# A change to a kernel

A Trainium2 kernel in raw Bass. Each change is traced through the code before it is run; then its result is given, and at the end why.

## The inputs

From the reference program:

~~~python
kernel_name = 'mk_xattn_seq_d1_seqx_r8_e6c2ed'
_drawn_inputs = setup_inputs
def setup_inputs(seed: int=0):
    np.random.seed(seed)
    _w = jnp.asarray
    def _rec_inputs():
        import jax
        import jax.numpy as jnp
        _rk = jax.random.key(seed)
        x = -0.0002928 + 1 * jax.random.normal(jax.random.fold_in(_rk, 1), (16, 100, 128), jnp.float32)
        _lenS = 100 - jax.random.randint(jax.random.fold_in(_rk, 7), (16,), 0, max(1, 100 // 4) + 1, jnp.int32)
        _lenS2 = 1444 - jax.random.randint(jax.random.fold_in(_rk, 8), (16,), 0, max(1, 1444 // 4) + 1, jnp.int32)
        _ctx_1024P = jax.random.normal(jax.random.fold_in(_rk, 11), (16, 16, 128), jnp.float32)
        _ctx_1024c = jax.random.dirichlet(jax.random.fold_in(_rk, 511), 0.3 * jnp.ones((16,), jnp.float32), (16, 1444))
        _ctx_1024t = jnp.einsum('bsk,bkd->bsd', _ctx_1024c, _ctx_1024P)
        _ctx_1024t = _ctx_1024t * jax.lax.rsqrt(jnp.mean(jnp.square(_ctx_1024t)) + 1e-12) * 0.953939
        ctx_1024 = -1.39393e-06 + 0.999914 * (_ctx_1024t + 0.3 * jax.random.normal(jax.random.fold_in(_rk, 611), (16, 1444, 128), jnp.float32))
        return (x, ctx_1024)
    x, ctx_1024 = _rec_inputs()
    def _L0_xattn_setup():
        import jax, jax.numpy as jnp
        import numpy as np
        B, L, D_E = (2, 256, 128)
        H, D_Q = (16, 64)
        EPS = 1e-05
        key = jax.random.key(seed)
        ks = jax.random.split(key, 12)
        s_in = 1.0 / np.sqrt(D_E)
        s_mid = 1.0 / np.sqrt(H * D_Q)
        return {'pre_q': jax.random.normal(ks[0], (B, L, D_E), jnp.float32), 'pre_k': jax.random.normal(ks[1], (B, L, D_E), jnp.float32), 'Wq': jax.random.normal(ks[2], (D_E, H * D_Q), jnp.float32) * s_in, 'bq': jnp.zeros((H * D_Q,), jnp.float32), 'Wk': jax.random.normal(ks[3], (D_E, H * D_Q), jnp.float32) * s_in, 'bk': jnp.zeros((H * D_Q,), jnp.float32), 'Wv': jax.random.normal(ks[4], (D_E, H * D_Q), jnp.float32) * s_in, 'bv': jnp.zeros((H * D_Q,), jnp.float32), 'Wo': jax.random.normal(ks[5], (H * D_Q, D_E), jnp.float32) * s_mid, 'bo': jnp.zeros((D_E,), jnp.float32), 'gamma': jnp.ones((D_E,), jnp.float32), 'beta': jnp.zeros((D_E,), jnp.float32)}
    _L0_xattn_all = _L0_xattn_setup()
    _L0_xattn_in = {k: v for k, v in _L0_xattn_all.items() if k in ('Wq', 'bq', 'Wk', 'bk', 'Wv', 'bv', 'Wo', 'bo', 'gamma', 'beta')}
    del _L0_xattn_all
    return {'x': x, 'ctx_1024': ctx_1024, 'L0_xattn_Wq': _L0_xattn_in['Wq'], 'L0_xattn_bq': _L0_xattn_in['bq'], 'L0_xattn_Wk': _L0_xattn_in['Wk'], 'L0_xattn_bk': _L0_xattn_in['bk'], 'L0_xattn_Wv': _L0_xattn_in['Wv'], 'L0_xattn_bv': _L0_xattn_in['bv'], 'L0_xattn_Wo': _L0_xattn_in['Wo'], 'L0_xattn_bo': _L0_xattn_in['bo'], 'L0_xattn_gamma': _L0_xattn_in['gamma'], 'L0_xattn_beta': _L0_xattn_in['beta']}
def setup_inputs(seed=0):
    import zlib
    import numpy as np
    out = dict(_drawn_inputs(seed))
    spreads = {'L0_xattn_bq': (0.0, 0.417),
     'L0_xattn_bk': (0.0, 0.8),
     'L0_xattn_bv': (0.0, 0.1),
     'L0_xattn_bo': (0.0, 0.1),
     'L0_xattn_gamma': (1.0, 0.2),
     'L0_xattn_beta': (0.0, 0.1)}
    factors = {}
    for name, (base, spread) in spreads.items():
        noise = np.random.default_rng([zlib.crc32(name.encode()), seed]).standard_normal(out[name].shape)
        drawn = base * np.exp(spread * noise) if base else spread * noise
        out[name] = jnp.asarray(drawn.astype(out[name].dtype))
    for name, factor in factors.items():
        out[name] = (out[name] * factor).astype(out[name].dtype)
    return out
~~~

## The kernel

This version passes the check below. Parts that the changes do not touch are left out, as marked.

~~~python
from contextlib import ExitStack
import concourse.bass as bass
from concourse import mybir
ALU = mybir.AluOpType
ACT = mybir.ActivationFunctionType
AX = mybir.AxisListType
F32 = mybir.dt.float32
F32R = mybir.dt.float32r
F16 = mybir.dt.float16
P = 128
HEAD_DIM = 64
EPS = 1e-5
RMAX = bass.bass_isa.ReduceOp.max
C_RANGE = 2.0 ** 14
P_RANGE = 2.0 ** 14
C_LEAST = 1e-30
UNROLL = 2
def cross_attention_kernel(nc, x, ctx_in, Wq, bq, Wk, bk, Wv, bv, Wo, bo, gamma, beta, out):
    B, QL, D = x.shape
    KL = ctx_in.shape[1]
    H = Wq.shape[1] // HEAD_DIM
    D_H = H * HEAD_DIM
    PAIRS = H // 2
    ROWS = H * QL
    KT = -(-KL // P)
    KTAIL = KL - (KT - 1) * P
    NBLK = -(-ROWS // P)
    ROW0 = [min(P * j, ROWS - P) for j in range(NBLK)]
    NEW_ROWS = [P] * (NBLK - 1) + [ROWS - P * (NBLK - 1)]
    KEYW = 482
    KEYCUT = [0, KEYW, KL - KEYW]
    TWICE = 3 * KEYW - KL
    LAG = 4
    TG = 4
    NT = KT // TG
    HG = 4
    NG = H // HG
    SLOTS = UNROLL * NBLK
    TURNS = B // UNROLL
    CT_AT = 0
    FIN_AT = LAG
    G_AT = FIN_AT + NG
    ROWS_AT = G_AT
    NORM_AT = ROWS_AT + 2
    CMAX_AT = 1
    SCALE_AT = CMAX_AT + NT + 1
    CHI_AT = SCALE_AT + 1
    LOAD_AT = 2
    STORE_AT = NBLK - 1
    with ExitStack() as es:
        def sb(name, shape, dt=F32):
            return es.enter_context(nc.sbuf_tensor(name, shape, dt))
        def sem(name):
            return es.enter_context(nc.semaphore(name))
# ... lines 55 to 59 left out
        bv_sb = sb("bv_sb", [P, PAIRS])
        bv_wide = sb("bv_wide", [P, PAIRS, P])
# ... lines 62 to 71 left out
        c_raw = sb("c_raw", [P, 2, KT, D])
        c_hl = sb("c_hl", [P, 2, KT, 2 * D], F16)
        c_max = sb("c_max", [P, 4])
# ... lines 75 to 80 left out
        g_raw = sb("g_raw", [P, H, QL])
        g_hi = sb("g_hi", [P, 2, ROWS], F32R)
        g_lo = sb("g_lo", [P, 2, ROWS], F32R)
# ... lines 84 to 104 left out
        ps = es.enter_context(nc.psum_tensor("ps", [P, 8, 512], F32))
        O_BANK, JOB_BANK = 6, 7
        s_w = [sem(f"w_loaded{i}") for i in range(3)]
        s_small = sem("small_loaded")
        s_x = [sem(f"x_loaded{i}") for i in range(2)]
        s_c = [sem(f"context_loaded{i}") for i in range(2)]
# ... lines 111 to 114 left out
        s_bvw = sem("bv_spread")
        s_part = sem("hi_part_ready")
        s_am = sem("context_group_max")
        s_cm = sem("context_partition_max")
        s_ca = sem("context_max")
# ... lines 120 to 125 left out
        s_eva = sem("prologue_bank_emptied_by_scalar")
        s_xres = sem("residual_ready")
        s_bq = sem("bq_loaded")
        s_bqz = sem("bq_blocks_zeroed")
        s_bqb = sem("bq_in_blocks")
        s_g0 = sem("first_queries_split")
        s_chl = sem("context_split")
        s_cth = sem("context_t_hi_ready")
        s_cts = sem("context_t_split")
        s_gs = sem("g_split")
# ... lines 136 to 148 left out
        s_gv = sem("queries_copied")
# ... lines 150 to 160 left out
        XG = 4
        J_X = 4
        J_C = J_X + 1
        J_A = J_C + NT
        J_B = J_A + NG
        J_G = J_B + 1
        J_V = J_G + NG
        J_R = J_V + 2
        J_M = J_R + 1
        J_XR = J_M + NG
        N_XR = B // XG - 1
        FREE = [NBLK - 1, NBLK + CT_AT + NT, 2 * NBLK - 1]
        ONCE = {0: J_V, 1: J_V + 1, CT_AT + NT: J_R}
        ONCE.update({FIN_AT + g: J_M + g for g in range(NG)})
        ONCE.update({FREE[g]: J_XR + g for g in range(N_XR)})
        N_SMALL = 5
        BY_SCALAR = [1, 3, J_A + 1, J_A + 3, J_V, J_V + 1, J_R, J_M, J_M + 1]
        BY_VECTOR = [k for k in range(J_XR + N_XR) if k not in BY_SCALAR]
        WARM_UP = 20
        def job_bank(k):
            if k >= J_V + 2:
                return ps[:, JOB_BANK, :]
            return ps[:, O_BANK if k >= J_V else 3 if k == J_V - 1 else k % 8, :]
        SCALE = float(HEAD_DIM) ** -0.5
        def every_other(g):
            first = g // 2 * 2 * HG + g % 2
            return slice(first, first + 2 * HG - 1, 2)
        def context_landed(b, par):
            return 32 * (b // UNROLL + 1) if isinstance(b, int) else 16 * (b - par) + 32
        def exists(k, slot, first, last):
            return (slot >= k or not first) and (slot - k < SLOTS or not last)
        def places(last):
            return range(SLOTS + (LAG if last else 0))
        def halves(t, slot):
            return 16 * (t * SLOTS // 2 + slot // 2 + 1) if isinstance(t, int) else 8 * SLOTS * t + 16 * (slot // 2 + 1)
        def batch_of(t, slot):
            return t * UNROLL + slot // NBLK
        def buffer_of(slot):
            j = slot % NBLK
            return j if j < 4 else (j - 4) % 3
        def previous(t, slot):
            return (t, slot) if slot >= 0 else (t - 1, slot + SLOTS)
        def emptied(eng, k):
            if k in BY_VECTOR:
                eng.wait_ge(s_evd, BY_VECTOR.index(k) + 1)
            else:
                eng.wait_ge(s_eva, BY_SCALAR.index(k) + 1)
        def wait_apart(eng, counter, value):
            eng.wait_ge(counter, value)
            if not isinstance(value, int):
                eng.sem_inc(s_idle, 1)
        block = es.enter_context(nc.Block())
        def turns(eng, step):
            step(0, True, False)
            with eng.Fori(1, TURNS - 1) as t:
                step(t, False, False)
            step(TURNS - 1, False, True)
        @block.sync
        def _(sp):
            def load_context(b, par):
                whole = ctx_in[bass.ds(b, 1), 0:(KT - 1) * P, :].rearrange("o (t p) d -> p (o t) d", p=P)
                tail = ctx_in[bass.ds(b, 1), (KT - 1) * P:KL, :].rearrange("o p d -> p o d")
                sp.dma_start(c_raw[:, par, 0:KT - 1, :], whole).then_inc(s_c[par], 16)
                sp.dma_start(c_raw[0:KTAIL, par, KT - 1:KT, :], tail).then_inc(s_c[par], 16)
            sp.sem_inc(s_out[1], 16)
            sp.dma_start(w_raw[0][:, :], Wq).then_inc(s_w[0], 16)
            sp.dma_start(x_sb[:, 0:XG, :], x[0:XG, :, :].rearrange("b q d -> q b d")).then_inc(s_x[0], 16)
            sp.wait_ge(s_zero, 1)
            load_context(0, 0)
            sp.dma_start(w_raw[2][:, :], Wv).then_inc(s_w[2], 16)
            sp.dma_start(wo_sb[:, :, :], Wo.rearrange("(c p) o -> p c o", p=P)).then_inc(s_small, 16)
            sp.dma_start(x_sb[:, XG:B, :], x[XG:B, :, :].rearrange("b q d -> q b d")).then_inc(s_x[1], 16)
            load_context(1, 1)
            def transpose_parts(n, slot, parts, out, s_ready, s_done, has_older):
                par = slot % 2
                wait_apart(sp, s_ready, n + 1)
                if has_older:
                    wait_apart(sp, s_pv, n - 1)
                sp.dma_start_transpose(out[:, par, :, :], parts[:, par, :]).then_inc(s_done[par], 16)
            def step(t, first, last):
                b_next = [t * UNROLL + u + UNROLL if first or last else sp.snap(t * UNROLL + u + UNROLL)
                          for u in range(UNROLL)]
                b_done = [t * UNROLL + u - 1 if first or last else sp.snap(t * UNROLL + u - 1)
                          for u in range(UNROLL)]
                for slot in places(last):
                    n, j, u = t * SLOTS + slot, slot % NBLK, slot // NBLK
                    b = t * UNROLL + u
                    if exists(2, slot, first, last):
                        transpose_parts(n - 2, (slot - 2) % SLOTS, p_lo, pt_lo, s_lo, s_tl, not first or slot > 3)
                    if exists(1, slot, first, last):
                        transpose_parts(n - 1, (slot - 1) % SLOTS, p_hi, pt_hi, s_hi, s_th, not first or slot > 2)
                    if j == LOAD_AT and slot < SLOTS and not last:
                        wait_apart(sp, s_chl, b + 1)
                        if first and u == 0:
                            sp.wait_ge(s_fill, J_C + NT)
                        else:
                            wait_apart(sp, s_ctj, NT * b)
                        load_context(b_next[u], u)
                    if j == STORE_AT and slot < SLOTS and not (first and u == 0):
                        wait_apart(sp, s_y, b + 1)
                        sp.dma_start(out[bass.ds(b_done[u], 1), :, :].rearrange("o q d -> q o d"),
                                     y[:, (u + 1) % 2:(u + 1) % 2 + 1, :]).then_inc(s_out[(u + 1) % 2], 16)
            turns(sp, step)
            sp.wait_ge(s_y, B + 1)
            sp.dma_start(out[B - 1, :, :], y[:, (B - 1) % 2, :]).then_inc(s_out[(B - 1) % 2], 16)
            sp.wait_ge(s_out[0], 16 * TURNS)
            sp.wait_ge(s_out[1], 16 * (TURNS + 1))
        @block.tensor
        def _(pe):
            def take(k):
                before = {J_V - 1: J_A + 3, J_V + 1: J_V, J_M: J_R}.get(k, k - 1 if J_M < k < J_XR else k - 8)
                if 0 <= before and not J_V <= k <= J_V and k != J_R and k < J_XR:
                    emptied(pe, before)
                return job_bank(k)
            def half_rows(h):
                return slice(HEAD_DIM * (h % 2), HEAD_DIM * (h % 2) + HEAD_DIM)
            def transpose_context(bank, par, g):
                for c in range(TG):
                    mm = pe.transpose(bank[:, c * P:(c + 1) * P], c_raw[:, par, TG * g + c, :], ident[:, :])
                return mm
            def project_queries(bank, b, g):
                for c in range(HG):
                    mm = pe.matmul(bank[:, c * QL:(c + 1) * QL], a_sb[:, HG * g + c, :],
                                   xT[:, bass.ds(b, 1), :].rearrange("p o q -> p (o q)"), start=True, stop=True)
                return mm
            def project_out(bank, par, heads):
                for h in heads:
                    mm = pe.matmul(bank[0:QL, 0:P], o_t[:, par, h * QL:(h + 1) * QL], m_sb[:, h, :],
                                   start=(h == 0), stop=(h == H - 1), skip_group_check=True)
                return mm
            def transpose_weights(i, half, k):
                bank = take(k)
                pe.wait_ge(s_w[i], 16)
                for c in range(4):
                    col = (4 * half + c) * P
                    mm = pe.transpose(bank[:, c * P:(c + 1) * P], w_raw[i][:, col:col + P], ident[:, :])
                mm.then_inc(s_fill, 1)
            def transpose_x(g, k):
                bank = take(k)
                for c in range(XG):
                    mm = pe.transpose(bank[:, c * QL:(c + 1) * QL], x_sb[:, XG * g + c, :], ident[0:QL, 0:QL])
                mm.then_inc(s_fill, 1)
            def head_products(lhs, rhs, g, k):
                bank = take(k)
                for c, h in enumerate(range(H)[every_other(g)]):
                    mm = pe.matmul(bank[:, c * P:(c + 1) * P], lhs[half_rows(h), h // 2, :],
                                   rhs[half_rows(h), h // 2, :], start=True, stop=True)
                mm.then_inc(s_fill, 1)
# ... lines 309 to 330 left out
            for g in range(NG):
                for k in range(J_A, J_A + 2 * (g // 2) + 2):
                    emptied(pe, k)
                project_queries(take(J_G + g), 0, g).then_inc(s_fill, 1)
            def bias_rows(k):
                bank = take(k)
                pe.wait_ge(s_small, 16 * N_SMALL)
                pe.wait_ge(s_const, 1)
                pe.wait_ge(s_bvw, 1)
                for c in range(PAIRS):
                    pe.matmul(bank[:, 0:P], bv_wide[:, c, :], wo_sb[:, c, :], start=(c == 0), stop=False)
                pe.matmul(bank[:, 0:P], ones_row[:, :], rows_sb[:, 0, :], start=False, stop=True)
                pe.matmul(bank[:, P:2 * P], ones_row[:, :], rows_sb[:, 1, :], start=True, stop=True)
                pe.matmul(bank[:, 2 * P:3 * P], ones_row[:, :], rows_sb[:, 2, :], start=True,
                          stop=True).then_inc(s_fill, 1)
            def once(k):
                if k == J_V:
                    emptied(pe, J_G + 1)
                if k < J_R:
                    transpose_weights(2, k - J_V, k)
                elif k == J_R:
                    pe.wait_ge(s_cts, NT)
                    bias_rows(k)
                elif k < J_XR:
                    for v in range(J_V, J_R):
                        emptied(pe, v)
                    head_products(w_t[2], wo_sb, k - J_M, k)
                else:
                    pe.wait_ge(s_x[1], 16)
                    if k == J_XR + 1:
                        pe.wait_ge(s_cts, 2 * NT)
                    else:
                        pe.wait_ge(s_gv, NG * (1 if k == J_XR else 2))
                    transpose_x(k - J_XR + 1, k)
            def scores(n, slot, has_older):
                par, row, bank = slot // NBLK, ROW0[slot % NBLK], 3 * (slot % 2)
                gh, gl = g_hi[:, par, row:row + P], g_lo[:, par, row:row + P]
                if has_older:
                    pe.wait_ge(s_exp, 2 * n - 2)
                for k in range(3):
                    a, e = KEYCUT[k], KEYCUT[k] + KEYW
                    o = ps[:, bank + k, 0:KEYW]
                    pe.matmul(o, gh, ct_hi[:, par, a:e], start=True, stop=False)
                    pe.matmul(o, gh, ct_lo[:, par, a:e], start=False, stop=False)
                    mm = pe.matmul(o, gl, ct_hi[:, par, a:e], start=False, stop=True)
                mm.then_inc(s_sc, 1)
            def weigh(n, t, slot, is_first):
                par, par_c = slot % 2, slot // NBLK
                new = NEW_ROWS[slot % NBLK]
                out_t = ps[:, O_BANK, 0:new]
                if not is_first:
                    pe.wait_ge(s_ot, n)
                if slot % NBLK == 0:
                    pe.wait_ge(s_chl, batch_of(t, slot) + 1)
                pe.wait_ge(s_th[par], halves(t, slot))
                for i in range(KT):
                    for part in range(2):
                        pe.matmul(out_t, c_hl[:, par_c, i, part * D:(part + 1) * D], pt_hi[:, par, i, P - new:P],
                                  start=(i == 0 and part == 0), stop=False)
                pe.wait_ge(s_tl[par], halves(t, slot))
                for i in range(KT):
                    mm = pe.matmul(out_t, c_hl[:, par_c, i, 0:D], pt_lo[:, par, i, P - new:P], start=False,
                                   stop=(i == KT - 1))
                mm.then_inc(s_pv, 1)
            def step(t, first, last):
                for slot in places(last):
                    n, j, u = t * SLOTS + slot, slot % NBLK, slot // NBLK
                    b = t * UNROLL + u
                    if exists(0, slot, first, last):
                        if j == 0 and not (first and u == 0):
                            pe.wait_ge(s_cts, NT * b)
                            pe.wait_ge(s_gs, b + 1)
                        if first and slot == 1:
                            for k in (J_V - 1, J_B, J_G):
                                emptied(pe, k)
                        if first and u == 0:
                            g = (ROW0[j] + P - 1) // (HG * QL)
                            pe.wait_ge(s_g0 if g < NG - 1 else s_gs, g + 1 if g < NG - 1 else 1)
                        scores(n, slot, not first or slot > 1)
                    if first and slot == LAG:
                        emptied(pe, J_R - 1)
                    if exists(LAG, slot, first, last):
                        weigh(n - LAG, *previous(t, slot - LAG), first and slot == LAG)
                    if slot >= SLOTS:
# ... lines 415 to 418 left out
                    ahead, behind = not (last and u == UNROLL - 1), not (first and u == 0)
                    if CT_AT <= j < CT_AT + NT and ahead:
                        if j == CT_AT:
                            emptied(pe, J_G + 2 if first and u == 0 else J_XR if first else J_XR + N_XR - 1)
                            pe.wait_ge(s_c[(u + 1) % 2], 32 * (t + 1 + u))
                        else:
                            pe.wait_ge(s_cts, NT * b + j - CT_AT)
                        transpose_context(bank, (u + 1) % 2, j - CT_AT).then_inc(s_ctj, 1)
                    elif FIN_AT <= j < G_AT and behind:
                        if j == FIN_AT:
                            if first:
                                for k in range(J_M, J_XR + 2):
                                    emptied(pe, k)
                            if ahead:
                                pe.wait_ge(s_cts, NT * (b + 1))
                            pe.wait_ge(s_ot, NBLK * b)
                        mm = project_out(bank, (u + 1) % 2, range(HG * (j - FIN_AT), HG * (j - FIN_AT + 1)))
                        if j == G_AT - 1:
                            mm.then_inc(s_fin, 1)
                    elif G_AT <= j < G_AT + NG and ahead:
                        if j > G_AT:
                            pe.wait_ge(s_gv, NG * b + j - G_AT)
                        elif behind:
                            pe.wait_ge(s_z, b)
                        else:
                            emptied(pe, J_XR - 1)
                        project_queries(bank, b + 1, j - G_AT).then_inc(s_gj, 1)
            pe.wait_ge(s_evd, BY_VECTOR.index(J_C + NT - 1) + 1)
            turns(pe, step)
            pe.wait_ge(s_ot, NBLK * B)
            project_out(ps[:, JOB_BANK, :], (B - 1) % 2, range(H)).then_inc(s_fin, 1)
        def empty_prologue(eng, jobs, s_done, copy, scaled):
            for k in jobs:
                eng.wait_ge(s_fill, k + 1)
                bank = job_bank(k)
                if k < J_X:
                    last = copy(w_t[k // 2][:, 4 * (k % 2):4 * (k % 2) + 4, :], split(bank, 4, P))
                elif k == J_X:
                    last = copy(xT[:, 0:XG, :], split(bank, XG, QL))
                elif k < J_B:
                    last = scaled(a_sb[:, every_other(k - J_A), :], split(bank, HG, P), SCALE)
                elif k == J_B:
                    last = scaled(gb_sb[:, :], bank[:, 0:H], SCALE)
                elif k < J_R:
                    last = copy(w_t[2][:, 4 * (k - J_V):4 * (k - J_V) + 4, :], split(bank, 4, P))
                elif k == J_R:
                    last = copy(rows_b[:, :, :], split(bank, 3, P))
                elif k < J_XR:
                    last = scaled(m_sb[:, every_other(k - J_M), :], split(bank, HG, P), 1.0 / P_RANGE)
                else:
                    g = k - J_XR + 1
                    last = copy(xT[:, XG * g:XG * g + XG, :], split(bank, XG, QL))
                last.then_inc(s_done, 1)
        def split(bank, n, w):
            return bank[:, 0:n * w].rearrange("p (n w) -> p n w", w=w)
        @block.vector
        def _(dve):
            def add_bias(g, bank):
                heads = slice(HG * g, HG * g + HG)
                return dve.tensor_tensor(g_raw[:, heads, :], split(bank, HG, QL),
                                         gb_sb[:, heads].unsqueeze(2).to_broadcast([P, HG, QL]), ALU.add)
            def context_t_lo(par, g, bank):
                a, e = TG * P * g, min(TG * P * (g + 1), KL)
                return dve.tensor_tensor(ct_lo[:, par, a:e], bank[:, 0:e - a], ct_hi[:, par, a:e].bitcast(F32),
                                         ALU.subtract)
# ... lines 484 to 488 left out
            scaled = lambda o, i, by: dve.tensor_scalar(o, i, by, None, ALU.mult)
            def empty(*jobs):
                empty_prologue(dve, jobs, s_evd, dve.tensor_copy, scaled)
            empty(0, 2)
            dve.wait_ge(s_bqz, 1)
            dve.wait_ge(s_bq, 16)
            dve.tensor_copy(bq_blk[0:HEAD_DIM, :, 0], bq_sb[0:HEAD_DIM, :])
            dve.tensor_copy(bq_blk[HEAD_DIM:P, :, 1], bq_sb[HEAD_DIM:P, :]).then_inc(s_bqb, 1)
            empty(J_X)
            for g in range(NT):
                dve.wait_ge(s_cth, g + 1)
                context_t_lo(0, g, job_bank(J_C + g)).then_inc(s_evd, 1)
            empty(J_A, J_A + 2, J_B)
            emptied(dve, J_B)
            def first_bias(g):
                dve.wait_ge(s_fill, J_G + g + 1)
                add_bias(g, job_bank(J_G + g)).then_inc(s_evd, 1)
            def first_lo(g):
                cols = slice(HG * QL * g, HG * QL * (g + 1))
                dve.wait_ge(s_part, g + 1)
                dve.tensor_tensor(g_lo[:, 0, cols], g_raw[:, HG * g:HG * g + HG, :].rearrange("p h q -> p (h q)"),
                                  g_hi[:, 0, cols].bitcast(F32),
                                  ALU.subtract).then_inc(s_g0 if g < NG - 1 else s_gs, 1)
            first_bias(0)
            first_bias(1)
            first_lo(0)
            first_bias(2)
            first_bias(3)
            first_lo(1)
            def row_max(n, slot):
                bank = 3 * (slot % 2)
                dve.wait_ge(s_sc, n + 1)
                dve.tensor_reduce(nmax[:, slot:slot + 1], ps[:, bank:bank + 3, 0:KEYW], AX.XY, ALU.max,
                                  negate=True).then_inc(s_nm, 1)
            def lo_part(n, t, slot, has_older):
                par = slot % 2
                dve.wait_ge(s_hi, n + 1)
                if has_older:
                    dve.wait_ge(s_tl[par], halves(t, slot) - 16)
                dve.scalar_tensor_tensor(out=p_lo[:, par, 0:KL], in0=p32[:, buffer_of(slot), :], scalar=rinv[:, slot:slot + 1],
                                         in1=p_hi[:, par, 0:KL], op0=ALU.mult, op1=ALU.subtract).then_inc(s_lo, 1)
            def row_inverse(n, slot):
                dve.wait_ge(s_exp, 2 * n + 2)
                dve.tensor_scalar(rsum[:, slot:slot + 1], psums[:, slot, 0:1], psums[:, slot, 1:2], 1.0 / P_RANGE,
                                  ALU.add, ALU.mult).then_inc(s_rs, 1)
                dve.wait_ge(s_rs, n + 1)
                dve.reciprocal(rinv[:, slot:slot + 1], rsum[:, slot:slot + 1]).then_inc(s_ri, 1)
            def context_max(b, par, g):
                if g == 0:
                    dve.wait_ge(s_c[par], context_landed(b, par))
                dve.tensor_reduce(c_max[:, g:g + 1], c_raw[:, par, TG * g:TG * g + TG, :].rearrange("p t d -> p (t d)"),
                                  AX.X, ALU.max, apply_absolute_value=True).then_inc(s_am, 1)
                if g == NT - 1:
                    dve.wait_ge(s_am, NT * b + NT)
                    dve.tensor_reduce(c_max[:, NT:NT + 1], c_max[:, 0:NT], AX.X, ALU.max).then_inc(s_cm, 1)
            def context_scale(b, par):
                dve.wait_ge(s_ca, b + 1)
                if not isinstance(b, int) or b > 1:
                    dve.wait_ge(s_ot, NBLK * (b - 1))
                dve.tensor_scalar(unscale[:, par:par + 1], c_top[:, :], C_LEAST, 1.0 / C_RANGE, ALU.max,
                                  ALU.mult).then_inc(s_us, 1)
                dve.wait_ge(s_us, b + 1)
                dve.reciprocal(alpha[:, par:par + 1], unscale[:, par:par + 1]).then_inc(s_al, 1)
            def take_context(b, par, g):
                dve.wait_ge(s_cth, NT * b + g + 1)
                context_t_lo(par, g, ps[:, JOB_BANK, :]).then_inc(s_cts, 1)
            def take_queries(b, g):
                dve.wait_ge(s_gj, NG * (b - 1) + g + 1)
                if g == 0:
                    dve.wait_ge(s_gs, b)
                add_bias(g, ps[:, JOB_BANK, :]).then_inc(s_gv, 1)
            def take_rows(b, par, has_older):
                dve.wait_ge(s_fin, b + 1)
                dve.wait_ge(s_xres, 2 if has_older else 1)
                if has_older:
                    dve.wait_ge(s_y, b)
                dve.tensor_tensor(z[:, par:par + 1, :], ps[0:QL, JOB_BANK, 0:D].unsqueeze(1), x_sb[:, bass.ds(b, 1), :],
                                  ALU.add).then_inc(s_z, 1)
                dve.wait_ge(s_z, b + 1)
                dve.bn_stats(stats[:, par, :], z[:, par, :]).then_inc(s_st, 1)
                wait_apart(dve, s_st, b + 1)
                dve.bn_aggr(mv[:, par, :], stats[:, par, :]).then_inc(s_ag, 1)
            def norm_rows(b, par):
                dve.wait_ge(s_rd, b + 1)
                dve.tensor_scalar(zn[:, par, :], z[:, par, :], mv[:, par, 0:1], rstd[:, par:par + 1], ALU.subtract,
                                  ALU.mult).then_inc(s_zn, 1)
            def step(t, first, last):
                for slot in places(last):
                    n, j, u = t * SLOTS + slot, slot % NBLK, slot // NBLK
                    b = t * UNROLL + u
                    ahead = slot < SLOTS and not (last and u == UNROLL - 1)
                    if exists(0, slot, first, last):
                        row_max(n, slot)
                    if first and slot == 0:
                        before_loop()
                    if CT_AT < j <= CT_AT + NT and ahead:
                        take_context(b + 1, (u + 1) % 2, j - CT_AT - 1)
                    if j == ROWS_AT and slot < SLOTS and not (first and u == 0):
                        take_rows(b - 1, (u + 1) % 2, not first)
# ... lines 588 to 600 left out
                        take_queries(b + 1, j - G_AT)
                    if j == NORM_AT and not (first and u == 0):
                        norm_rows(b - 1, (u + 1) % 2)
            def before_loop():
                for g in range(2, NG):
                    first_lo(g)
                for g in range(NT):
                    context_max(0, 0, g)
                dve.wait_ge(s_small, 16 * N_SMALL)
                dve.tensor_copy(bv_wide[:, :, :],
                                bv_sb[:, :].unsqueeze(2).to_broadcast([P, PAIRS, P])).then_inc(s_bvw, 1)
                context_scale(0, 0)
            turns(dve, step)
            take_rows(B - 1, (B - 1) % 2, True)
            norm_rows(B - 1, (B - 1) % 2)
        @block.scalar
        def _(act):
            act.dma_start(w_raw[1][:, :], Wk).then_inc(s_w[1], 16)
            act.dma_start(bq_sb[:, :], bq.rearrange("(c p) -> p c", p=P), allow_slow_non_contiguous=True).then_inc(s_bq, 16)
            act.dma_start(bv_sb[:, :], bv.rearrange("(c p) -> p c", p=P), allow_slow_non_contiguous=True).then_inc(s_small, 16)
            for i, r in enumerate((bo, gamma, beta)):
                act.dma_start(rows_sb[:, i, :], r.rearrange("(o d) -> o d", o=1)).then_inc(s_small, 16)
            act.wait_ge(s_ident, 1)
            act.activation(table[:, :], ident[:, 0:1], ACT.Exp)
            def context_t_hi(par, g, bank):
                a, e = TG * P * g, min(TG * P * (g + 1), KL)
                act.copy(ct_hi[:, par, a:e], bank[:, 0:e - a]).then_inc(s_cth, 1)
            scaled = lambda o, i, by: act.mul(o, i, by)
            empty_prologue(act, (1, 3), s_eva, act.copy, scaled)
            for g in range(NT):
                act.wait_ge(s_fill, J_C + g + 1)
                context_t_hi(0, g, job_bank(J_C + g))
            empty_prologue(act, (J_A + 1, J_A + 3), s_eva, act.copy, scaled)
            for g in range(NG):
                emptied(act, J_G + g)
                cols = slice(HG * QL * g, HG * QL * (g + 1))
                act.copy(g_hi[:, 0, cols], g_raw[:, HG * g:HG * g + HG, :].rearrange("p h q -> p (h q)")).then_inc(s_part, 1)
            def exponentials(n, slot, has_older):
                buf, bank = buffer_of(slot), 3 * (slot % 2)
                act.wait_ge(s_nm, n + 1)
                if has_older:
                    act.wait_ge(s_lo, n - 2)
                act.activation(p32[:, buf, 0:2 * KEYW].rearrange("p (k w) -> p k w", w=KEYW), ps[:, bank:bank + 2, 0:KEYW],
                               ACT.Exp, bias=nmax[:, slot:slot + 1], accum_out=psums[:, slot, 0:1]).then_inc(s_exp, 1)
                act.activation(p32[:, buf, 2 * KEYW:KL], ps[:, bank + 2, TWICE:KEYW], ACT.Exp,
                               bias=nmax[:, slot:slot + 1], accum_out=psums[:, slot, 1:2]).then_inc(s_exp, 1)
            def hi_part(n, t, slot, has_older):
                par = slot % 2
                act.wait_ge(s_ri, n + 1)
                if has_older:
                    act.wait_ge(s_th[par], halves(t, slot) - 16)
                act.activation(p_hi[:, par, 0:KL], p32[:, buffer_of(slot), :], ACT.Copy, scale=rinv[:, slot:slot + 1]).then_inc(s_hi, 1)
            def context_hi(b, par, g):
                if g == 0:
                    act.wait_ge(s_al, b + 1)
                    if not isinstance(b, int) or b > 1:
                        act.wait_ge(s_pv, NBLK * (b - 1))
                tiles = slice(TG * g, TG * g + TG)
                act.activation(c_hl[:, par, tiles, 0:D], c_raw[:, par, tiles, :], ACT.Copy,
                               scale=alpha[:, par:par + 1]).then_inc(s_chi, 1)
            def take_result(n, slot, b, has_older):
                act.wait_ge(s_pv, n + 1)
                j, par = slot % NBLK, slot // NBLK
                if j == 0 and has_older:
                    act.wait_ge(s_fin, b - 1)
                end, new = ROW0[j] + P, NEW_ROWS[j]
                act.activation(o_t[:, par, end - new:end], ps[:, O_BANK, 0:new], ACT.Copy,
                               scale=unscale[:, par:par + 1]).then_inc(s_ot, 1)
# ... lines 669 to 691 left out
        def _(pool):
# ... lines 693 to 698 left out
            def split_parts(hi, lo, raw, count, s_done):
                pool.tensor_copy(hi, raw).then_inc(s_part, 1)
                wait_apart(pool, s_part, count)
                done = pool.tensor_tensor(lo, raw, hi.bitcast(F32), ALU.subtract)
                if s_done is not None:
                    done.then_inc(s_done, 1)
            def context_top(b):
                wait_apart(pool, s_cm, b + 1)
                pool.partition_all_reduce(c_top[:, :], c_max[:, NT:NT + 1], P, RMAX).then_inc(s_ca, 1)
            def context_lo(b, par):
                wait_apart(pool, s_chi, NT * b + NT)
                flat = "p t d -> p (t d)"
                pool.tensor_scalar(c_scaled[:, :], c_raw[:, par, :, :].rearrange(flat), alpha[:, par:par + 1], 1.0,
                                   ALU.mult, ALU.mult).then_inc(s_cs, 1)
                wait_apart(pool, s_cs, b + 1)
                pool.tensor_tensor(c_hl[:, par, :, D:2 * D], c_scaled[:, :].rearrange("p (t d) -> p t d", d=D),
                                   c_hl[:, par, :, 0:D], ALU.subtract).then_inc(s_chl, 1)
            def split_queries(b, par, g):
                cols = slice(HG * QL * g, HG * QL * (g + 1))
                split_parts(g_hi[:, par, cols], g_lo[:, par, cols],
                            g_raw[:, HG * g:HG * g + HG, :].rearrange("p h q -> p (h q)"), NG * b + g + 1,
                            s_gs if g == NG - 1 else None)
            def inverse_deviation(b, par):
                wait_apart(pool, s_ag, b + 1)
                pool.tensor_scalar(vpe[:, par:par + 1], mv[:, par, 1:2], EPS, None, ALU.add).then_inc(s_vp, 1)
                wait_apart(pool, s_vp, b + 1)
                pool.tensor_tensor(rstd[:, par:par + 1], vpe[:, par:par + 1], mhalf[:, :], ALU.pow).then_inc(s_rd, 1)
            def scale_rows(b, par, counted):
                wait_apart(pool, s_zn, b + 1)
                pool.tensor_tensor(zg[:, par, :], zn[:, par, :], rows_b[0:QL, 1, :], ALU.mult).then_inc(s_zg, 1)
                wait_apart(pool, s_zg, b + 1)
                if not isinstance(counted, int) or counted > 0:
                    wait_apart(pool, s_out[par], 16 * counted)
                pool.tensor_tensor(y[:, par, :], zg[:, par, :], rows_b[0:QL, 2, :], ALU.add).then_inc(s_y, 1)
            context_top(0)
            context_lo(0, 0)
            def add_residual(a, e):
                pool.tensor_tensor(x_sb[:, a:e, :], x_sb[:, a:e, :], rows_b[0:QL, 0:1, :].to_broadcast([QL, e - a, D]),
                                   ALU.add).then_inc(s_xres, 1)
            def step(t, first, last):
                for u in range(UNROLL):
# ... lines 740 to 744 left out
                    if not (last and u == UNROLL - 1):
                        for g in range(NG):
                            wait_apart(pool, s_gv, NG * b + g + 1)
                            split_queries(b + 1, other, g)
                    if not (first and u == 0):
# ... lines 750 to 753 left out
                        emptied(pool, J_R)
                        add_residual(0, XG)
                    elif first:
                        emptied(pool, J_XR + N_XR - 1)
                        add_residual(XG, B)
            turns(pool, step)
            inverse_deviation(B - 1, (B - 1) % 2)
            scale_rows(B - 1, (B - 1) % 2, TURNS)
_INS = ['x', 'ctx_1024', 'L0_xattn_Wq', 'L0_xattn_bq', 'L0_xattn_Wk', 'L0_xattn_bk', 'L0_xattn_Wv', 'L0_xattn_bv',
        'L0_xattn_Wo', 'L0_xattn_bo', 'L0_xattn_gamma', 'L0_xattn_beta']
_OUTS = [((16, 100, 128), 'float32')]
def kernel(**inputs):
# ... lines 766 to 771 left out
    for name in _INS:
        a = _np.ascontiguousarray(inputs[name])
        arrays[f"in_{name}_dram"] = a
        args.append(nc.dram_tensor(f"in_{name}_dram", a.shape, _mybir.dt.from_np(a.dtype), kind="ExternalInput").ap())
    for i, (shape, dtype) in enumerate(_OUTS):
        dt = _mybir.dt.from_np(_np.dtype(dtype))
        args.append(nc.dram_tensor(f"out_{i}_dram", shape, dt, kind="ExternalOutput").ap())
# ... lines 779 to 783 left out
~~~

## The check

Each version is built for the chip and then run in the instruction-level simulator with its race detector on. The run must end, and the outputs must be finite and agree with the reference within bounds. A version can fail by a data race, a semaphore race, a deadlock, NaN or inf, wrong values, a read of memory that it has not written, or a refusal by the build. The simulator fills memory that was never written with NaN and refuses most reads of bytes that still belong to an earlier tile.

## Change 1, to the kernel above

~~~diff
--- before.py
+++ after.py
@@ -126,6 +126,7 @@
         s_eva = sem("prologue_bank_emptied_by_scalar")
         s_xres = sem("residual_ready")
         s_bq = sem("bq_loaded")
+        s_bvl = sem("bv_loaded")
         s_bqz = sem("bq_blocks_zeroed")
         s_bqb = sem("bq_in_blocks")
         s_g0 = sem("first_queries_split")
@@ -165,17 +166,16 @@
         J_B = J_A + NG
         J_G = J_B + 1
         J_V = J_G + NG
-        J_R = J_V + 2
-        J_M = J_R + 1
-        J_XR = J_M + NG
-        N_XR = B // XG - 1
-        FREE = [NBLK - 1, NBLK + CT_AT + NT, 2 * NBLK - 1]
-        ONCE = {0: J_V, 1: J_V + 1, CT_AT + NT: J_R}
+        J_X1 = J_V + 2
+        J_M = J_X1 + 1
+        J_R = J_M + NG
+        J_X2 = J_R + 1
+        N_PRO = J_X2 + B // XG - 2
+        ONCE = {0: J_V, 1: J_V + 1, CT_AT + NT: J_X1, NBLK - 1: J_R, NBLK + CT_AT + NT: J_X2, 2 * NBLK - 1: J_X2 + 1}
         ONCE.update({FIN_AT + g: J_M + g for g in range(NG)})
-        ONCE.update({FREE[g]: J_XR + g for g in range(N_XR)})
-        N_SMALL = 5
-        BY_SCALAR = [1, 3, J_A + 1, J_A + 3, J_V, J_V + 1, J_R, J_M, J_M + 1]
-        BY_VECTOR = [k for k in range(J_XR + N_XR) if k not in BY_SCALAR]
+        N_SMALL = 4
+        BY_SCALAR = [1, 3, J_A + 1, J_A + 3, J_V, J_V + 1, J_M, J_M + 1, J_R]
+        BY_VECTOR = [k for k in range(N_PRO) if k not in BY_SCALAR]
         WARM_UP = 20
         def job_bank(k):
             if k >= J_V + 2:
@@ -268,9 +268,20 @@
         @block.tensor
         def _(pe):
             def take(k):
-                before = {J_V - 1: J_A + 3, J_V + 1: J_V, J_M: J_R}.get(k, k - 1 if J_M < k < J_XR else k - 8)
-                if 0 <= before and not J_V <= k <= J_V and k != J_R and k < J_XR:
-                    emptied(pe, before)
+                if k == J_V:
+                    emptied(pe, J_G + 1)
+                elif k == J_X1:
+                    pe.wait_ge(s_cts, NT)
+                elif k == J_R:
+                    pe.wait_ge(s_gv, NG)
+                elif k == J_X2:
+                    pe.wait_ge(s_cts, 2 * NT)
+                elif k == J_X2 + 1:
+                    pe.wait_ge(s_gv, 2 * NG)
+                elif k == J_V - 1:
+                    emptied(pe, J_A + 3)
+                elif k >= 8:
+                    emptied(pe, k - 1 if k > J_V else k - 8)
                 return job_bank(k)
             def half_rows(h):
                 return slice(HEAD_DIM * (h % 2), HEAD_DIM * (h % 2) + HEAD_DIM)
@@ -344,24 +355,17 @@
                 pe.matmul(bank[:, 2 * P:3 * P], ones_row[:, :], rows_sb[:, 2, :], start=True,
                           stop=True).then_inc(s_fill, 1)
             def once(k):
-                if k == J_V:
-                    emptied(pe, J_G + 1)
-                if k < J_R:
+                if k < J_X1:
                     transpose_weights(2, k - J_V, k)
                 elif k == J_R:
-                    pe.wait_ge(s_cts, NT)
                     bias_rows(k)
-                elif k < J_XR:
-                    for v in range(J_V, J_R):
+                elif J_M <= k < J_R:
+                    for v in range(J_V, J_X1):
                         emptied(pe, v)
                     head_products(w_t[2], wo_sb, k - J_M, k)
                 else:
                     pe.wait_ge(s_x[1], 16)
-                    if k == J_XR + 1:
-                        pe.wait_ge(s_cts, 2 * NT)
-                    else:
-                        pe.wait_ge(s_gv, NG * (1 if k == J_XR else 2))
-                    transpose_x(k - J_XR + 1, k)
+                    transpose_x(1 if k == J_X1 else k - J_X2 + 2, k)
             def scores(n, slot, has_older):
                 par, row, bank = slot // NBLK, ROW0[slot % NBLK], 3 * (slot % 2)
                 gh, gl = g_hi[:, par, row:row + P], g_lo[:, par, row:row + P]
@@ -408,7 +412,7 @@
                             pe.wait_ge(s_g0 if g < NG - 1 else s_gs, g + 1 if g < NG - 1 else 1)
                         scores(n, slot, not first or slot > 1)
                     if first and slot == LAG:
-                        emptied(pe, J_R - 1)
+                        emptied(pe, J_X1 - 1)
                     if exists(LAG, slot, first, last):
                         weigh(n - LAG, *previous(t, slot - LAG), first and slot == LAG)
                     if slot >= SLOTS:
@@ -419,7 +423,7 @@
                     ahead, behind = not (last and u == UNROLL - 1), not (first and u == 0)
                     if CT_AT <= j < CT_AT + NT and ahead:
                         if j == CT_AT:
-                            emptied(pe, J_G + 2 if first and u == 0 else J_XR if first else J_XR + N_XR - 1)
+                            emptied(pe, J_G + 2 if first and u == 0 else J_R if first else N_PRO - 1)
                             pe.wait_ge(s_c[(u + 1) % 2], 32 * (t + 1 + u))
                         else:
                             pe.wait_ge(s_cts, NT * b + j - CT_AT)
@@ -427,7 +431,7 @@
                     elif FIN_AT <= j < G_AT and behind:
                         if j == FIN_AT:
                             if first:
-                                for k in range(J_M, J_XR + 2):
+                                for k in range(J_M, J_X2 + 1):
                                     emptied(pe, k)
                             if ahead:
                                 pe.wait_ge(s_cts, NT * (b + 1))
@@ -441,7 +445,7 @@
                         elif behind:
                             pe.wait_ge(s_z, b)
                         else:
-                            emptied(pe, J_XR - 1)
+                            emptied(pe, J_R - 1)
                         project_queries(bank, b + 1, j - G_AT).then_inc(s_gj, 1)
             pe.wait_ge(s_evd, BY_VECTOR.index(J_C + NT - 1) + 1)
             turns(pe, step)
@@ -459,14 +463,14 @@
                     last = scaled(a_sb[:, every_other(k - J_A), :], split(bank, HG, P), SCALE)
                 elif k == J_B:
                     last = scaled(gb_sb[:, :], bank[:, 0:H], SCALE)
-                elif k < J_R:
+                elif k < J_X1:
                     last = copy(w_t[2][:, 4 * (k - J_V):4 * (k - J_V) + 4, :], split(bank, 4, P))
                 elif k == J_R:
                     last = copy(rows_b[:, :, :], split(bank, 3, P))
-                elif k < J_XR:
+                elif J_M <= k < J_R:
                     last = scaled(m_sb[:, every_other(k - J_M), :], split(bank, HG, P), 1.0 / P_RANGE)
                 else:
-                    g = k - J_XR + 1
+                    g = 1 if k == J_X1 else k - J_X2 + 2
                     last = copy(xT[:, XG * g:XG * g + XG, :], split(bank, XG, QL))
                 last.then_inc(s_done, 1)
         def split(bank, n, w):
@@ -489,6 +493,14 @@
             scaled = lambda o, i, by: dve.tensor_scalar(o, i, by, None, ALU.mult)
             def empty(*jobs):
                 empty_prologue(dve, jobs, s_evd, dve.tensor_copy, scaled)
+            def context_max(b, par, g):
+                if g == 0:
+                    dve.wait_ge(s_c[par], context_landed(b, par))
+                dve.tensor_reduce(c_max[:, g:g + 1], c_raw[:, par, TG * g:TG * g + TG, :].rearrange("p t d -> p (t d)"),
+                                  AX.X, ALU.max, apply_absolute_value=True).then_inc(s_am, 1)
+                if g == NT - 1:
+                    dve.wait_ge(s_am, NT * b + NT)
+                    dve.tensor_reduce(c_max[:, NT:NT + 1], c_max[:, 0:NT], AX.X, ALU.max).then_inc(s_cm, 1)
             empty(0, 2)
             dve.wait_ge(s_bqz, 1)
             dve.wait_ge(s_bq, 16)
@@ -498,23 +510,22 @@
             for g in range(NT):
                 dve.wait_ge(s_cth, g + 1)
                 context_t_lo(0, g, job_bank(J_C + g)).then_inc(s_evd, 1)
-            empty(J_A, J_A + 2, J_B)
+            empty(J_A)
+            context_max(0, 0, 0)
+            empty(J_A + 2)
+            context_max(0, 0, 1)
+            context_max(0, 0, 2)
+            empty(J_B)
             emptied(dve, J_B)
             def first_bias(g):
                 dve.wait_ge(s_fill, J_G + g + 1)
                 add_bias(g, job_bank(J_G + g)).then_inc(s_evd, 1)
-            def first_lo(g):
-                cols = slice(HG * QL * g, HG * QL * (g + 1))
-                dve.wait_ge(s_part, g + 1)
-                dve.tensor_tensor(g_lo[:, 0, cols], g_raw[:, HG * g:HG * g + HG, :].rearrange("p h q -> p (h q)"),
-                                  g_hi[:, 0, cols].bitcast(F32),
-                                  ALU.subtract).then_inc(s_g0 if g < NG - 1 else s_gs, 1)
-            first_bias(0)
-            first_bias(1)
-            first_lo(0)
-            first_bias(2)
-            first_bias(3)
-            first_lo(1)
+            for g in range(NG):
+                first_bias(g)
+                if g == 1:
+                    dve.wait_ge(s_part, 1)
+                    dve.tensor_tensor(g_lo[:, 0, 0:HG * QL], g_raw[:, 0:HG, :].rearrange("p h q -> p (h q)"),
+                                      g_hi[:, 0, 0:HG * QL].bitcast(F32), ALU.subtract).then_inc(s_g0, 1)
             def row_max(n, slot):
                 bank = 3 * (slot % 2)
                 dve.wait_ge(s_sc, n + 1)
@@ -533,14 +544,6 @@
                                   ALU.add, ALU.mult).then_inc(s_rs, 1)
                 dve.wait_ge(s_rs, n + 1)
                 dve.reciprocal(rinv[:, slot:slot + 1], rsum[:, slot:slot + 1]).then_inc(s_ri, 1)
-            def context_max(b, par, g):
-                if g == 0:
-                    dve.wait_ge(s_c[par], context_landed(b, par))
-                dve.tensor_reduce(c_max[:, g:g + 1], c_raw[:, par, TG * g:TG * g + TG, :].rearrange("p t d -> p (t d)"),
-                                  AX.X, ALU.max, apply_absolute_value=True).then_inc(s_am, 1)
-                if g == NT - 1:
-                    dve.wait_ge(s_am, NT * b + NT)
-                    dve.tensor_reduce(c_max[:, NT:NT + 1], c_max[:, 0:NT], AX.X, ALU.max).then_inc(s_cm, 1)
             def context_scale(b, par):
                 dve.wait_ge(s_ca, b + 1)
                 if not isinstance(b, int) or b > 1:
@@ -577,11 +580,13 @@
                     n, j, u = t * SLOTS + slot, slot % NBLK, slot // NBLK
                     b = t * UNROLL + u
                     ahead = slot < SLOTS and not (last and u == UNROLL - 1)
+                    if first and CT_AT < slot <= CT_AT + NT:
+                        take_context(1, 1, slot - CT_AT - 1)
                     if exists(0, slot, first, last):
                         row_max(n, slot)
                     if first and slot == 0:
-                        before_loop()
-                    if CT_AT < j <= CT_AT + NT and ahead:
+                        context_scale(0, 0)
+                    if CT_AT < j <= CT_AT + NT and ahead and not (first and u == 0):
                         take_context(b + 1, (u + 1) % 2, j - CT_AT - 1)
                     if j == ROWS_AT and slot < SLOTS and not (first and u == 0):
                         take_rows(b - 1, (u + 1) % 2, not first)
@@ -601,15 +606,6 @@
                         take_queries(b + 1, j - G_AT)
                     if j == NORM_AT and not (first and u == 0):
                         norm_rows(b - 1, (u + 1) % 2)
-            def before_loop():
-                for g in range(2, NG):
-                    first_lo(g)
-                for g in range(NT):
-                    context_max(0, 0, g)
-                dve.wait_ge(s_small, 16 * N_SMALL)
-                dve.tensor_copy(bv_wide[:, :, :],
-                                bv_sb[:, :].unsqueeze(2).to_broadcast([P, PAIRS, P])).then_inc(s_bvw, 1)
-                context_scale(0, 0)
             turns(dve, step)
             take_rows(B - 1, (B - 1) % 2, True)
             norm_rows(B - 1, (B - 1) % 2)
@@ -617,7 +613,7 @@
         def _(act):
             act.dma_start(w_raw[1][:, :], Wk).then_inc(s_w[1], 16)
             act.dma_start(bq_sb[:, :], bq.rearrange("(c p) -> p c", p=P), allow_slow_non_contiguous=True).then_inc(s_bq, 16)
-            act.dma_start(bv_sb[:, :], bv.rearrange("(c p) -> p c", p=P), allow_slow_non_contiguous=True).then_inc(s_small, 16)
+            act.dma_start(bv_sb[:, :], bv.rearrange("(c p) -> p c", p=P), allow_slow_non_contiguous=True).then_inc(s_bvl, 16)
             for i, r in enumerate((bo, gamma, beta)):
                 act.dma_start(rows_sb[:, i, :], r.rearrange("(o d) -> o d", o=1)).then_inc(s_small, 16)
             act.wait_ge(s_ident, 1)
@@ -730,7 +726,16 @@
                 if not isinstance(counted, int) or counted > 0:
                     wait_apart(pool, s_out[par], 16 * counted)
                 pool.tensor_tensor(y[:, par, :], zg[:, par, :], rows_b[0:QL, 2, :], ALU.add).then_inc(s_y, 1)
+            pool.wait_ge(s_bvl, 16)
+            pool.tensor_copy(bv_wide[:, :, :],
+                             bv_sb[:, :].unsqueeze(2).to_broadcast([P, PAIRS, P])).then_inc(s_bvw, 1)
             context_top(0)
+            for g in range(1, NG):
+                cols = slice(HG * QL * g, HG * QL * (g + 1))
+                pool.wait_ge(s_part, g + 1)
+                pool.tensor_tensor(g_lo[:, 0, cols], g_raw[:, HG * g:HG * g + HG, :].rearrange("p h q -> p (h q)"),
+                                   g_hi[:, 0, cols].bitcast(F32),
+                                   ALU.subtract).then_inc(s_g0 if g < NG - 1 else s_gs, 1)
             context_lo(0, 0)
             def add_residual(a, e):
                 pool.tensor_tensor(x_sb[:, a:e, :], x_sb[:, a:e, :], rows_b[0:QL, 0:1, :].to_broadcast([QL, e - a, D]),
@@ -754,7 +759,7 @@
                         emptied(pool, J_R)
                         add_residual(0, XG)
                     elif first:
-                        emptied(pool, J_XR + N_XR - 1)
+                        emptied(pool, N_PRO - 1)
                         add_residual(XG, B)
             turns(pool, step)
             inverse_deviation(B - 1, (B - 1) % 2)
~~~

### Trace

1. Diff in order.
 - New semaphore `s_bvl`.
 - Job numbers change: J_V=17, J_X1=19, J_M=20..23, J_R=24, J_X2=25 and 26, N_PRO=27. ONCE becomes {0:17, 1:18, 3:19, 4..7:20..23, 12:24, 16:25, 25:26}. N_SMALL goes 5 to 4, and BY_SCALAR is now 1,3,9,11,17,18,20,21,24.
 - `take` gets explicit waits; `once` loses them.
 - PE `emptied` calls are renamed; `empty_prologue` is re-indexed.
 - DVE: `context_max` for batch 0 moves before the first queries; only group 0 of `g_lo` stays on DVE. `take_context(1,1,·)` in the first turn goes before `row_max`. `before_loop` is gone.
 - ACT: the bv load counts on `s_bvl`.
 - Pool: writes `bv_wide`, and `g_lo` groups 1 to 3, incrementing `s_g0`, `s_g0`, `s_gs`. Its final `emptied` is renamed.

2. Constants: KT=12, NT=3, NG=4, NBLK=13, SLOTS=26, QL=100, HG*QL=400. ONCE issues jobs 17,18,19,20..23,24,25,26 in rising order, so `eng.wait_ge(s_fill, k + 1)` still names the right job. BY_VECTOR is 0,2,4,5,6,7,8,10,12,13..16,19,22,23,25,26. The printed DVE prologue empties 0,2,4,5,6,7,8,10,12,13..16 in that order, so the counts agree.

3. Does bank 7 stay exclusive under the new `take`? Job 19 waits `s_cts` 3, after the three context groups of slots 0..2. Jobs 20..23 each wait for k-1. `project_queries` at slot 8 waits `emptied(pe, J_R - 1)`, job 23. Job 24 at slot 12 waits `s_gv` 4. The transposes at slot 13 wait for J_R. Job 25 waits `s_cts` 6, FIN at slot 17 waits for 20..25, and job 26 waits `s_gv` 8. The next turn waits for N_PRO-1=26. The bank chain is closed. Job 17 takes O_BANK after job 14, job 18 after 17, and `weigh` at slot 4 after 18, as before.

4. Is xT ready for its readers? Group 1 (batches 4..7) is job 19, group 2 is 25, group 3 is 26; `k - J_X2 + 2` gives 2 and 3. All are forced before the second turn by the wait for 26. In-place `add_residual(XG, B)` waits for job 26, after the transposes have read x_sb. For `add_residual(0, XG)`, batches 0..3 were transposed by job 4 and J_R is later. Sound.

5. bv_wide: Pool waits `s_bvl` 16, copies [128,8,128] in SBUF, and increments `s_bvw`; `bias_rows` waits on it. N_SMALL=4 counts wo, bo, gamma and beta. The operands are SBUF only, legal for Pool.

6. context_max for batch 0: group 0 waits `context_landed(0,0)` = 32, which covers both loads of c_raw parity 0. The final reduce waits `s_am` 3, and `context_top(0)` waits `s_cm` 1. Nothing on DVE there waits for what Pool does from `context_top` on, so no cycle appears. `context_scale(0,0)` waits `s_ca`, given by Pool's `context_top`, which comes ahead of Pool's `g_lo` work; Pool's new wait `s_bvl` comes from a DMA. No cycle in these.

7. Can moving `take_context` before `row_max` hang? DVE slot 1 now needs `s_cth` 4 before `row_max(1)`. ACT's `context_t_hi` place in its step is left out (partly left out: kernel, step). If ACT performs group 0 before `exponentials(1)`, it closes; the printed lines cannot decide it.

8. Pool's `g_lo` for groups 1..3: the lines are `pool.wait_ge(s_part, g + 1)` and `.then_inc(s_g0 if g < NG - 1 else s_gs, 1)`. g_raw group g was written by DVE `first_bias(g)`, ACT waited `emptied(act, J_G + g)` before copying g_hi, and Pool waits on that copy. Its reads are ordered. The write of g_lo[:,0,400:1600] is disjoint from DVE's 0:400.

9. Who increments `s_g0`, and in what order? Before, all increments came from DVE in order 0,1,2. Now group 0's comes from DVE and those of groups 1 and 2 from Pool. PE waits at slot j with g=(ROW0[j]+127)//400: slots 0,1,2 give g=0, so `s_g0` >= 1; slot 3 gives 511//400=1, so >= 2; slot 6 gives 895//400=2, so >= 3.

10. Is DVE's increment forced before Pool's first? Pool for g=1 waits `s_bvl`, `s_cm` 1 (from before the first biases) and `s_part` 2. `s_part` 2 comes from ACT's second g_hi copy, which waits only for `emptied(J_G + 1)`, that is `first_bias(1)`. DVE runs its subtraction for group 0 after `first_bias(1)`, waiting `s_part` 1. So after `first_bias(1)`, DVE's group-0 subtraction runs beside ACT's group-1 copy and then Pool's group-1 subtraction. No wait joins DVE's result to Pool's increment. The Trainium skill's overview says that engines are independent and meet only through semaphores.

11. Consequence: the value `s_g0` = 1 can come from Pool's group 1. PE's `wait_ge(s_g0, 1)` at slot 0 is meant to cover `gl = g_lo[:, 0, 0:128]`, which DVE writes. That wait can be met by either increment. Likewise >= 2 at slot 3 can be met by Pool's two alone. The ordinary timing has DVE first, but nothing enforces it. This is a wait that different increments can meet.

12. Another place: the order of J_R and J_M is swapped. Formerly `bias_rows` (slot 3) waited `s_small` 80, covering wo_sb before `head_products(w_t[2], wo_sb, ...)` at slots 4..7. Now `bias_rows` is at slot 12, and `before_loop`'s `s_small` wait is gone. The printed waits before `head_products`, among them jobs 17, 18, k-1, and `s_x[1]` from job 19, do not count on `s_small`. `s_x[1]` belongs to a later DMA on the SP queue; the Trainium skill's DMA page says completion is not FIFO per issuing engine. So no wait on `s_small` orders the wo_sb load before PE's read at slot 4: a possible data race, unless another wait of PE covers the load.

13. Ranking: the `s_g0` ambiguity is met at slot 0, on increments made before the first scores, and follows wholly from printed lines. A wo_sb race, if there is one, would come at slot 4. The forecast is a semaphore race on `s_g0` first, with a data race the main alternative.

Verdict before the run: it fails with a semaphore race (chance of passing: 5 in 100).

### Result

The version failed with a semaphore race.

~~~text
SemaphoreRace: PE (I-900) waits for semaphore $129 first_queries_split >= 1, which can be met by DVE (I-5420) (incremented it to 1) and also by Pool (I-7540) (incremented it to 2): on hardware the wait may pass after either.
~~~

## Trying a fix

Steps 9 to 11 found this: PE (I-900) waits for semaphore $129, `first_queries_split` >= 1, which DVE (I-5420) brings to 1, while Pool (I-7540), whose increment brings it to 2, waits for nothing that DVE's increment precedes. Step 12's missing wait for `wo_sb` is mended too.

~~~diff
--- before.py
+++ after.py
@@ -363,4 +363,5 @@
                     for v in range(J_V, J_X1):
                         emptied(pe, v)
+                    pe.wait_ge(s_small, 16 * N_SMALL)
                     head_products(w_t[2], wo_sb, k - J_M, k)
                 else:
@@ -731,4 +732,5 @@
                              bv_sb[:, :].unsqueeze(2).to_broadcast([P, PAIRS, P])).then_inc(s_bvw, 1)
             context_top(0)
+            pool.wait_ge(s_g0, 1)
             for g in range(1, NG):
                 cols = slice(HG * QL * g, HG * QL * (g + 1))
~~~

Pool's increments of `s_g0` now come after DVE's, so counts 1, 2 and 3 each name one set of finished groups. DVE's subtraction needs only `s_part` 1, so no cycle arises. The wait for 64 on `s_small` counts four loads that depend on no later work. What remains is the left-out order of `context_t_hi` and the exponentials on ACT against the moved `take_context`, which could still hang, or a wait in a left-out line. Chance of passing: 83 in 100.

The patched version passed the check.

The patched version passed and was not run on a chip. The wait for `s_g0` cures the race. It gives up a possible overlap of Pool's group-1 subtraction with DVE's group-0 one; a second counter for Pool would keep it. Calling the `wo_sb` wait "missing" goes too far, as step 12's proviso shows. The forecast's doubt about a hang on ACT did not come true.

## Why change 1 failed

The message shows the fault. PE's wait for a count of at least 1 is meant to count DVE's increment, and Pool's is ordered neither after that wait nor after DVE's increment. An increment that a wait does not count is safe if it is ordered after either of the two. Before the change DVE alone incremented `s_g0`, in group order, and that protected PE's waits. A chip could give wrong values (not run): engines meet only through semaphores, as the Trainium skill's architecture page states, so an early Pool increment would let PE read unwritten `g_lo`.

The trace in hindsight. The forecast was right. Step 10 decided it, by finding that nothing joins DVE's group-0 result to Pool's increment; step 11 drew the wait from it.

Step 11 is false in "can be met by Pool's two alone". Before slot 3, PE passes `emptied(pe, k)` for `J_V - 1` at slot 1. Job 16 is `first_bias(3)`, which follows DVE's subtraction on DVE's FIFO queue, so DVE's increment is already in. The exposed wait is slot 0's. This does not change the verdict.

Step 7 rests on ACT's left-out step; the patched version keeps the order of `take_context` and `row_max` and ends, so the hang doubt is settled. Step 12's `wo_sb` doubt turns on whether another PE wait, such as that for `s_c[1]` >= 32 at slot 0, covers the load. The failing run did not report that race, and the patched version has a wait for it, so neither printed run decides whether the wait was needed.

To carry over. When a change moves some of a counter's increments to another engine, check for every wait on that counter that each increment it does not count is ordered after the wait, or after the increments that it counts. Where neither holds, order the second writer's increments after the first's, as the wait for `s_g0` on Pool does here, or split the counter per writer.
